# A change to a kernel

A Trainium2 kernel in Tile for eight cores. Each change is traced through the code before it is run; then its result is given, and at the end why.

## The inputs

From the reference program:

~~~python
kernel_name = 'mk_metaformer_d1_conv_nchw256_42d1e8'
~~~

The reference program's inputs, by name, type and shape, before any split over the cores:

~~~text
x: bfloat16 [4, 256, 64, 64]
L0_conv_wq: bfloat16 [64, 256]
L0_conv_bq: bfloat16 [64]
L0_conv_wk: bfloat16 [64, 256]
L0_conv_bk: bfloat16 [64]
L0_conv_wv: bfloat16 [256, 256]
L0_conv_bv: bfloat16 [256]
L0_ffn_attention_mask: bfloat16 [8, 1, 1, 4096]
L0_ffn_wr: bfloat16 [256, 1]
L0_ffn_br: bfloat16 [1]
L0_ffn_w1: bfloat16 [256, 1024]
L0_ffn_b1: bfloat16 [1024]
L0_ffn_w2: bfloat16 [1024, 256]
L0_ffn_b2: bfloat16 [256]
~~~

## The kernel

This version passes the check below. Lines that stand in the diff are not repeated here, as marked.

~~~python
from contextlib import ExitStack
import concourse.bass as bass
from concourse import mybir
from concourse.masks import make_identity
from concourse.libnrt import PhysicalAddress, get_dma_mask_from_physical, logical_to_physical_core_id
F32 = mybir.dt.float32
BF = mybir.dt.bfloat16
ALU = mybir.AluOpType
# ... lines 9 to 15 stand in the diff
ACT = mybir.EngineType.Activation
POOL = mybir.EngineType.Pool
SP = mybir.EngineType.SP
def route(arm, rank):
    phys = logical_to_physical_core_id(arm.logical - arm.logical % 8 + rank, arm.node_id_4)
    pa = PhysicalAddress.from_phys(phys, node_id=arm.node_id_4)
    return dict(pid=pa.pnc, routing_id=pa.rid, dma_engine_mask=get_dma_mask_from_physical(int(arm) % 128, phys))
def arrivals(arm, senders):
    me = int(arm) % 128
    base = arm.logical - arm.logical % 8
    total = 0
    for r in senders:
        src = logical_to_physical_core_id(base + r, arm.node_id_4)
        total += bin(get_dma_mask_from_physical(src, me)).count("1")
    return total
def input_shard_spec():
    return {"x": (("core_a", "core_b"), None, None, None)}
def kernel(tc, ins, outs):
    nc = tc.nc
    with tc.manual_schedule(engines={PE, DVE, ACT, POOL}):
        _kernel(tc, nc, ins, outs)
def _kernel(tc, nc, ins, outs):
    x, out = ins["x"], outs[0]
    wq, bq = ins["L0_conv_wq"], ins["L0_conv_bq"]
    wk = ins["L0_conv_wk"]
    wv, bv = ins["L0_conv_wv"], ins["L0_conv_bv"]
    wr, br = ins["L0_ffn_wr"], ins["L0_ffn_br"]
    w1, b1 = ins["L0_ffn_w1"], ins["L0_ffn_b1"]
    w2, b2 = ins["L0_ffn_w2"], ins["L0_ffn_b2"]
    pid_s = nc.sync.partition_id()
    pid_v = nc.vector.partition_id()
    half = pid_s % 2
    batch_v = pid_v // 2
    with ExitStack() as es:
        cp = es.enter_context(tc.sbuf_pool(name="const", bufs=1))
        wp = es.enter_context(tc.sbuf_pool(name="work", bufs=2))
        att = tc.sbuf_pool(name="att", bufs=1)
        at = att.__enter__()
        pre = tc.sbuf_pool(name="pre", bufs=1)
        pp = pre.__enter__()
        wvs = pp.tile([128, 2, 256], BF, name="wvs")
        nc.scalar.dma_start(out=wvs[:], in_=wv[:, :].rearrange("(t p) c -> p t c", p=128))
        wqk = pp.tile([128, 256], BF, name="wqk")
        nc.scalar.dma_start(out=wqk[0:64, :], in_=wk[:, :])
        nc.scalar.dma_start(out=wqk[64:128, :], in_=wq[:, :])
        xs = pp.tile([128, 2, 2048], BF, name="xs")
        for g in range(4):
            nc.sync.dma_start(
                out=xs[:, :, g * 512 : (g + 1) * 512].rearrange("p h (a b) -> p h a b", b=64),
                in_=x[0].rearrange("(h p) a b -> p h a b", p=128)[:, :, bass.ds(half * 32 + g * 8, 8), :],
            )
        bqd = cp.tile([128, 1], BF, name="bqd")
        nc.sync.dma_start(out=bqd[0:64, :], in_=bq[:].unsqueeze(1))
        nc.sync.dma_start(out=bqd[64:128, :], in_=bq[:].unsqueeze(1))
        bvb = cp.tile([128, 256], BF, name="bvb")
        nc.sync.dma_start(out=bvb[:], in_=bv[:].partition_broadcast(128))
        wrb = cp.tile([128, 256], BF, name="wrb")
        nc.sync.dma_start(out=wrb[:], in_=wr[:, 0].partition_broadcast(128))
        brb = cp.tile([128, 1], BF, name="brb")
        nc.sync.dma_start(out=brb[:], in_=br[:].partition_broadcast(128))
        w1s = cp.tile([128, 2, 1024], BF, name="w1s")
        nc.sync.dma_start(out=w1s[:], in_=w1[:, :].rearrange("(t p) h -> p t h", p=128))
        w2s = cp.tile([128, 8, 256], BF, name="w2s")
        nc.sync.dma_start(out=w2s[:], in_=w2[:, :].rearrange("(t p) d -> p t d", p=128))
        b1s = cp.tile([128, 8], BF, name="b1s")
        nc.sync.dma_start(out=b1s[:], in_=b1[:].rearrange("(t p) -> p t", p=128), allow_slow_non_contiguous=True)
        b2s = cp.tile([128, 2], BF, name="b2s")
        nc.sync.dma_start(out=b2s[:], in_=b2[:].rearrange("(t p) -> p t", p=128), allow_slow_non_contiguous=True)
        warm = cp.tile([128, 512], BF, name="warm")
        nc.vector.memset(warm[:], 0.0)
        warm2 = cp.tile([128, 1], BF, name="warm2")
        nc.scalar.activation(out=warm2[:], in_=warm[:, 0:1], func=ACTF.Exp)
        ident = cp.tile([128, 128], BF, name="ident")
        make_identity(nc, ident[:])
        ones = cp.tile([128, 128], BF, name="ones")
        nc.gpsimd.memset(ones[:], 1.0)
        nhalf = cp.tile([128, 8], F32, name="nhalf")
        nc.gpsimd.memset(nhalf[:], -0.5)
        kvo = [at.tile([128, KVW], BF, name=f"kvo{g}") for g in range(4)]
        kvr = [at.tile([128, KVW], BF, name=f"kvr{g}") for g in range(4)]
        for g in range(4):
            nc.gpsimd.memset(kvo[g][:, 0:1032].rearrange("p (a b) -> p a b", b=258)[:, :, 256:258], 1.0)
        def v_of(mt):
            t = (kvo if mt < 16 else kvr)[(mt % 16) // 4]
            return t[:, (mt % 4) * 258 : (mt % 4) * 258 + 257]
        def k_of(pair):
            t = (kvo if pair < 8 else kvr)[(pair % 8) // 2]
            return t[:, 1032 + (pair % 2) * 128 : 1032 + (pair % 2) * 128 + 128]
        qT = cp.tile([128, 2048], BF, name="qT")
        xT = at.tile([128, 16, 256], F32, name="xT")
        uT = cp.tile([128, 2, 2048], BF, name="uT")
        baseT = cp.tile([128, 2, 2048], BF, name="baseT")
        uu = cp.tile([128, 16, 256], BF, name="uu")
        bb = cp.tile([128, 16, 256], BF, name="bb")
        wmine = cp.tile([128, 16], F32, name="wmine")
        yT = cp.tile([128, 2, 2048], BF, name="yT")
        bank = es.enter_context(ExitStack())
        low = bank.enter_context(tc.psum_pool(name="ps_low", bufs=1, reuse_waits="tile"))
        upper = tc.psum_pool(name="ps_x", bufs=1, reuse_waits="tile")
        psx = upper.__enter__()
        turns = [0]
        def bank_tile(shape, dt, name, at=None):
            if at is None:
                at = turns[0] % 3
                turns[0] += 1
            return low.tile(shape, dt, name=name, tag=f"b{at}")
        for i in range(9):
            pw = bank_tile([128, 512], F32, "pw")
            nc.tensor.matmul(pw[:], lhsT=warm[:, 0:128], rhs=warm[:], start=True, stop=True)
        wb = cp.tile([128, 2, 384], BF, name="wb")
        x2 = pp.tile([128, 2, 2048], BF, name="x2")
        rstd = pp.tile([128, 16], F32, name="rstd")
        pst = bank_tile([128, 16, 2], F32, "pst", at=3)
        def square(g):
            sl = slice(g * 512, (g + 1) * 512)
            nc.vector.tensor_tensor(out=x2[:, 0, sl], in0=xs[:, 0, sl], in1=xs[:, 0, sl], op=ALU.mult)
            nc.scalar.activation(out=x2[:, 1, sl], in_=xs[:, 1, sl], func=ACTF.Square)
        def sums(g):
            for j in range(4 * g, 4 * g + 4):
                sj = slice(j * 128, (j + 1) * 128)
                for k, src in enumerate([xs, x2]):
                    for h in range(2):
                        nc.tensor.matmul(
# ... lines 139 to 156 stand in the diff
        for i, src in enumerate(wsrc):
            nc.vector.reduce_sum(rs[:, i : i + 1], src, axis=AX.X)
        nc.vector.tensor_scalar(out=rs[:], in0=rs[:], scalar1=1.0 / 256, scalar2=None, op0=ALU.mult)
        for i, src in enumerate(wsrc):
            nc.vector.tensor_scalar(
                out=wc[:, i, :], in0=src, scalar1=rs[:, i : i + 1], scalar2=256.0, op0=ALU.subtract, op1=ALU.mult
            )
        square(0)
        for h in range(2):
            pt = bank_tile([128, 384], BF, "pt")
            for i in range(3):
                nc.tensor.transpose(pt[:, i * 128 : (i + 1) * 128], wc[:, i, h * 128 : (h + 1) * 128], ident[:])
            nc.vector.tensor_copy(out=wb[:, h, :], in_=pt[:])
        def residual(g):
            px = bank_tile([128, 1024], BF, "px", at=g)
            for j in range(4):
                for h in range(2):
                    nc.tensor.transpose(
                        px[:, (j * 2 + h) * 128 : (j * 2 + h + 1) * 128],
                        xs[:, h, (g * 4 + j) * 128 : (g * 4 + j + 1) * 128], ident[:],
                    )
            nc.vector.tensor_tensor(
                out=xT[:, 4 * g : 4 * g + 4, :],
                in0=px[:].rearrange("p (a b) -> p a b", b=256),
                in1=bvb[:].unsqueeze(1).to_broadcast([128, 4, 256]),
                op=ALU.add,
            )
        def project(pr):
            ps = psx.tile([128, 2, 512], F32, name="psx", bufs=2)
            for j in range(2):
                sl = slice((pr * 2 + j) * 128, (pr * 2 + j + 1) * 128)
                for h in range(2):
                    nc.tensor.matmul(
                        ps[:, j, 0:384], lhsT=xs[:, h, sl], rhs=wb[:, h, :], start=(h == 0), stop=(h == 1)
                    )
            return pr, ps
        def evict(pr, ps):
            r2 = rstd[:, pr * 2 : pr * 2 + 2]
            kk = wp.tile([128, 2, 64], BF, name="kk", bufs=6)
            nc.vector.tensor_tensor(
                out=kk[:], in0=ps[:, :, 256:320], in1=r2.unsqueeze(2).to_broadcast([128, 2, 64]), op=ALU.mult
            )
            qq = wp.tile([128, 2, 2, 64], BF, name="qq", bufs=6)
            nc.vector.tensor_tensor(
                out=qq[:], in0=ps[:, :, 320:384].unsqueeze(2).to_broadcast([128, 2, 2, 64]),
                in1=r2.unsqueeze(2).unsqueeze(3).to_broadcast([128, 2, 2, 64]), op=ALU.mult,
            )
            for j in range(2):
                mt = pr * 2 + j
                nc.scalar.activation(
# ... lines 207 to 213 stand in the diff
                for j in range(2):
                    nc.tensor.transpose(
# ... lines 216 to 247 stand in the diff
                rank = arm.logical % 8
                for g in range(4):
                    cc.remote_dma(kvr[g][:], kvo[g][:], remote_sem=cc.sems[g], **route(arm, rank ^ 1))
                for g in range(4):
# ... lines 252 to 258 stand in the diff
            nc.vector.reduce_sum(wsum[:], wrb[:], axis=AX.X)
            nc.vector.tensor_scalar(out=wsum[:], in0=wsum[:], scalar1=1.0 / 256, scalar2=None, op0=ALU.mult)
            nc.vector.tensor_scalar(out=wrc[:], in0=wrb[:], scalar1=wsum[:], scalar2=None, op0=ALU.subtract)
            bnd = cp.tile([128, 1], F32, name="bnd")
            nc.vector.tensor_tensor_reduce(
                out=junk[:], in0=wrc[:], in1=wrc[:], scale=256.0, scalar=1e-30, op0=ALU.mult, op1=ALU.add,
# ... lines 265 to 286 stand in the diff
        def exchange():
            with tc.collective(replica_groups=GROUPS, shared_outs=[every[:]], sems=1) as cc:
                (recv,) = cc.sems
                n = cc.remote_dma_broadcast_einops(every[:], wmine[:], remote_sem=recv, repeat="R p f -> S p R f")
                cc.wait_inc(recv, n, acquire=[every[:]])
# ... lines 292 to 340 stand in the diff
        def scores(ch, b):
            s = pss.tile([128, 4, 512], F32, name="s")
            qs = slice(ch * 512, (ch + 1) * 512)
            for pr in range(2):
                for u in range(2):
                    nc.tensor.matmul(
                        s[:, pr * 2 + u, :], lhsT=k_of(b * 2 + pr)[u * 64 : u * 64 + 64, :],
                        rhs=qT[u * 64 : u * 64 + 64, qs], start=True, stop=True,
                    )
            pt = wp.tile([128, 4, 512], BF, name="pexp", bufs=3)
            for pr in range(2):
                nc.scalar.activation(
                    out=pt[:, pr * 2 : pr * 2 + 2, :], in_=s[:, pr * 2 : pr * 2 + 2, :], func=ACTF.Exp
                )
            return ch, b, pt
        def av(ch, b, pt):
            nonlocal acc
            if b == 0:
                acc = [bank_tile([128, 512], F32, f"acc{i}", at=i) for i in range(4)]
            order = [(j, nt) for j in range(4) for nt in range(4)]
            if b in (0, 7):
                order.sort(key=lambda o: o[1])
            for j, nt in order:
                mt = b * 4 + j
                nc.tensor.matmul(
                    acc[nt][:, 0:257], lhsT=pt[:, j, nt * 128 : (nt + 1) * 128], rhs=v_of(mt),
                    start=(mt == 0), stop=(mt == 31),
                )
        todo = [(ch, b) for ch in range(4) for b in range(8)]
        pend = scores(0, 0)
        for g in range(4):
            residual(g)
        later_constants()
        pre.__exit__(None, None, None)
        for nxt in todo[1:] + [None]:
            new = scores(*nxt) if nxt else None
            if nxt is None:
# ... lines 378 to 390 stand in the diff
            tc.psum_pool(name="ps_f", bufs=1, reuse_waits="tile") as psf,
        ):
            def flip(ch, src, dst, eng):
                cs = slice(ch * 512, (ch + 1) * 512)
                pu = psf.tile([128, 2, 512], BF, name="pu", bufs=2)
                for nt in range(4):
                    for h in range(2):
                        nc.tensor.transpose(
                            pu[:, h, nt * 128 : (nt + 1) * 128], src[:, ch * 4 + nt, h * 128 : (h + 1) * 128], ident[:]
                        )
                if eng is nc.scalar:
                    nc.scalar.copy(out=dst[:, :, cs], in_=pu[:])
                else:
                    nc.vector.tensor_copy(out=dst[:, :, cs], in_=pu[:])
            def ffn(ch):
                cs = slice(ch * 512, (ch + 1) * 512)
                hT = wp.tile([128, 8, 512], BF, name="hT")
                py = [psf.tile([128, 512], F32, name=f"py{dh}") for dh in range(2)]
                def back(ht):
                    for dh in range(2):
                        nc.tensor.matmul(
# ... lines 412 to 435 stand in the diff
                    )
                yield
            def threshold():
                wq = cp.tile([128, NROUND, 32], F32, name="wq")
                nc.vector.tensor_scalar(
                    out=wq[:, 0, :].rearrange("p (a b) -> p a b", b=16), in0=every[:, bass.ds(batch_v * 2, 2), :],
# ... lines 442 to 495 stand in the diff
                        return
# ... lines 497 to 556 stand in the diff
~~~

## The check

Each version is built for the chip and then run in the instruction-level simulator with its race detector on. The run must end, and the outputs must be finite and agree with the reference within bounds. A version can fail by a data race, a semaphore race, a deadlock, NaN or inf, wrong values, a read of memory that it has not written, or a refusal by the build. The simulator fills memory that was never written with NaN and refuses most reads of bytes that still belong to an earlier tile. Tile gives a tile its slot at its first write; tiles of one tag take their slots in the order in which the code first writes them, while other ready work may be reordered; a deadlock over slots is found when the kernel is built.

## Change 1, to the kernel above

~~~diff
--- before.py
+++ after.py
@@ -9,7 +9,9 @@
 ACTF = mybir.ActivationFunctionType
 AX = mybir.AxisListType
 GROUPS = [list(range(8))]
-NROUND = 6
+NROUND = 8
+NWAY = 8
+NT = NWAY - 1
 KVW = 4 * 258 + 2 * 128
 PE = mybir.EngineType.PE
 DVE = mybir.EngineType.DVE
@@ -139,18 +141,18 @@
                             pst[:, j, k : k + 1], lhsT=src[:, h, sj], rhs=ones[:, 0:1],
                             start=(j == 0 and k == 0 and h == 0), stop=(k == 1 and h == 1), skip_group_check=True,
                         )
-        def scales(g):
-            sl = slice(g * 4, g * 4 + 4)
-            t0 = wp.tile([128, 4], F32, name="t0")
+        def scales(a, b):
+            sl = slice(a, b)
+            t0 = wp.tile([128, b - a], F32, name=f"t0_{b - a}")
             nc.vector.tensor_copy(out=t0[:], in_=pst[:, sl, 0])
-            t1 = wp.tile([128, 4], F32, name="t1")
+            t1 = wp.tile([128, b - a], F32, name=f"t1_{b - a}")
             nc.vector.tensor_tensor(out=t1[:], in0=t0[:], in1=t0[:], op=ALU.mult)
-            t2 = wp.tile([128, 4], F32, name="t2")
+            t2 = wp.tile([128, b - a], F32, name=f"t2_{b - a}")
             nc.vector.scalar_tensor_tensor(
                 out=t2[:], in0=pst[:, sl, 1], scalar=256.0, in1=t1[:], op0=ALU.mult, op1=ALU.subtract
             )
             nc.vector.tensor_scalar(out=t2[:], in0=t2[:], scalar1=0.0, scalar2=65536e-6, op0=ALU.max, op1=ALU.add)
-            nc.gpsimd.tensor_tensor(out=rstd[:, sl], in0=t2[:], in1=nhalf[:, 0:4], op=ALU.pow)
+            nc.gpsimd.tensor_tensor(out=rstd[:, sl], in0=t2[:], in1=nhalf[:, 0 : b - a], op=ALU.pow)
         rs = cp.tile([128, 3], F32, name="rs")
         wc = pp.tile([128, 3, 256], BF, name="wc")
         wsrc = [wvs[:, 0, :], wvs[:, 1, :], wqk[:]]
@@ -207,7 +209,7 @@
                     out=v_of(mt)[:, 0:256], in_=ps[:, j, 0:256], func=ACTF.Copy, scale=rstd[:, mt : mt + 1]
                 )
             return kk, qq
-        def turn(g, kqs):
+        def turn(kqs):
             pk = bank_tile([128, 768], BF, "pk")
             for i, (kk, qq) in enumerate(kqs):
                 nc.tensor.transpose(pk[:, i * 128 : (i + 1) * 128], kk[:].rearrange("p a b -> p (a b)"), ident[:])
@@ -216,32 +218,39 @@
                         pk[:, 256 + (i * 2 + j) * 128 : 256 + (i * 2 + j + 1) * 128],
                         qq[:, j].rearrange("p a b -> p (a b)"), ident[:],
                     )
+            return pk
+        def unturn(g, pk):
             nc.vector.tensor_copy(out=kvo[g][:, 1032:1288], in_=pk[:, 0:256])
             nc.scalar.activation(
                 out=qT[:, g * 512 : (g + 1) * 512], in_=pk[:, 256:768], func=ACTF.Identity, bias=bqd[:], scale=1.0
             )
         sums(0)
-        scales(0)
+        scales(0, 4)
         pend = [project(0)]
         square(1)
         sums(1)
-        scales(1)
+        scales(4, 8)
+        square(2)
+        square(3)
+        sums(2)
+        sums(3)
+        kqs = []
         pend.append(project(1))
-        kqs = []
-        for p in range(2, 8):
+        kqs.append(evict(*pend.pop(0)))
+        scales(8, 16)
+        pend.append(project(2))
+        kqs.append(evict(*pend.pop(0)))
+        pks = []
+        for p in range(3, 8):
+            pend.append(project(p))
+            if p % 2:
+                pks.append(turn(kqs[p - 3 : p - 1]))
             kqs.append(evict(*pend.pop(0)))
-            if p < 4:
-                square(p)
-                sums(p)
-                scales(p)
-            pend.append(project(p))
-            if p >= 4 and p % 2 == 0:
-                turn(p // 2 - 2, kqs[:2])
-                kqs = kqs[2:]
-        for _ in range(2):
-            kqs.append(evict(*pend.pop(0)))
-        turn(2, kqs[:2])
-        turn(3, kqs[2:])
+            if p % 2 == 0:
+                unturn(p // 2 - 2, pks[p // 2 - 2])
+        kqs.append(evict(*pend.pop(0)))
+        unturn(2, pks[2])
+        unturn(3, turn(kqs[6:8]))
         upper.__exit__(None, None, None)
         with tc.collective(replica_groups=GROUPS, shared_outs=[t[:] for t in kvr], sems=4, stream="kv") as cc:
             for arm in tc.SwitchCoreId([POOL], n=128):
@@ -252,7 +261,7 @@
                     cc.wait_inc(cc.sems[g], arrivals(arm, [rank ^ 1]), acquire=[kvr[g][:]])
         def later_constants():
             nc.gpsimd.iota(
-                jj[:], pattern=[[1, 15]], base=1, channel_multiplier=0, allow_small_or_imprecise_dtypes=True
+                jj[:], pattern=[[1, NT]], base=1, channel_multiplier=0, allow_small_or_imprecise_dtypes=True
             )
             nc.vector.tensor_copy(out=brf[:], in_=brb[:])
             wsum = cp.tile([128, 1], F32, name="wsum")
@@ -265,22 +274,15 @@
                 accum_out=bnd[:],
             )
             nc.gpsimd.tensor_tensor(out=bnd[:], in0=bnd[:], in1=nhalf[:, 0:1], op=ALU.pow)
-            nc.vector.reciprocal(out=bnd[:], in_=bnd[:])
-            babs = cp.tile([128, 1], F32, name="babs")
-            nc.vector.tensor_scalar(out=babs[:], in0=brf[:], scalar1=-1.0, scalar2=None, op0=ALU.mult)
-            nc.vector.tensor_tensor(out=babs[:], in0=babs[:], in1=brf[:], op=ALU.max)
-            nc.vector.scalar_tensor_tensor(
-                out=bnd[:], in0=bnd[:], scalar=1.01, in1=babs[:], op0=ALU.mult, op1=ALU.add
-            )
-            nc.vector.reciprocal(out=binv[:], in_=bnd[:])
-            nc.vector.tensor_scalar(out=binv[:], in0=binv[:], scalar1=1.0 / 2.02, scalar2=None, op0=ALU.mult)
-            nc.vector.tensor_scalar(out=grid[:], in0=jj[:], scalar1=1.0 / 16, scalar2=None, op0=ALU.mult)
+            nc.vector.tensor_scalar(out=binv[:], in0=bnd[:], scalar1=1.0 / 2.02, scalar2=None, op0=ALU.mult)
+            nc.vector.tensor_scalar(out=grid[:], in0=jj[:], scalar1=1.0 / NWAY, scalar2=None, op0=ALU.mult)
             nc.vector.memset(lo0[:], 0.0)
-        jj = cp.tile([128, 15], F32, name="jj")
-        grid = cp.tile([128, 15], F32, name="grid")
+        jj = cp.tile([128, NT], F32, name="jj")
+        grid = cp.tile([128, NT], F32, name="grid")
         brf = cp.tile([128, 1], F32, name="brf")
         wrc = cp.tile([128, 256], F32, name="wrc")
         junk = cp.tile([128, 256], F32, name="junk")
+        junka = cp.tile([128, 256], BF, name="junka")
         binv = cp.tile([128, 1], F32, name="binv")
         lo0 = cp.tile([128, 1], F32, name="lo0")
         every = cp.tile([128, 8, 16], F32, name="every")
@@ -292,49 +294,59 @@
         def post(ch, acc):
             last = ch == 3
             lr = wp.tile([128, 4], F32, name="lr")
-            tt = at.tile([128, 4, 256], F32, name="tt", bufs=2)
-            mv = wp.tile([128, 4, 2], F32, name="mv")
+            tt = cp.tile([128, 4, 256], F32, name="tt", bufs=2)
+            mean = wp.tile([128, 4], F32, name="mean")
+            rsd = wp.tile([128, 4], F32, name="rsd")
             dot = wp.tile([128, 4], F32, name="dot")
-            pj = wp.tile([128, 4, 256], F32, name="pj", bufs=1)
+            s1 = wp.tile([128, 4], F32, name="s1")
+            s2 = wp.tile([128, 4], F32, name="s2")
             ve = wp.tile([128, 4], F32, name="ve")
             sl = slice(ch * 4, ch * 4 + 4)
-            def moments(nt):
-                bs = wp.tile([128, nc.vector.BN_STATS_DIM], F32, name="bs")
-                nc.vector.bn_stats(out=bs[:], in_=tt[:, nt, :])
-                nc.vector.bn_aggr(out=mv[:, nt, :], in_=bs[:])
-            def scale(a, b):
-                nc.vector.tensor_scalar(out=ve[:, a:b], in0=mv[:, a:b, 1], scalar1=1e-5, scalar2=None, op0=ALU.add)
-                nc.gpsimd.tensor_tensor(out=ve[:, a:b], in0=ve[:, a:b], in1=nhalf[:, a:b], op=ALU.pow)
             for nt in range(4):
-                nc.vector.reciprocal(out=lr[:, nt : nt + 1], in_=acc[nt][:, 256:257])
+                c = slice(nt, nt + 1)
+                nc.vector.reciprocal(out=lr[:, c], in_=acc[nt][:, 256:257])
                 nc.vector.scalar_tensor_tensor(
-                    out=tt[:, nt, :], in0=acc[nt][:, 0:256], scalar=lr[:, nt : nt + 1], in1=xT[:, ch * 4 + nt, :],
-                    op0=ALU.mult, op1=ALU.add,
+                    out=tt[:, nt, :], in0=acc[nt][:, 0:256], scalar=lr[:, c], in1=xT[:, ch * 4 + nt, :],
+                    op0=ALU.mult, op1=ALU.add, accum_out=s1[:, c],
                 )
+                nc.scalar.activation(out=junka[:], in_=tt[:, nt, :], func=ACTF.Square, accum_out=s2[:, c])
                 if last:
-                    nc.gpsimd.tensor_tensor(out=pj[:, nt, :], in0=tt[:, nt, :], in1=wrc[:], op=ALU.mult)
-                    moments(nt)
-                    if nt == 2:
-                        scale(0, 3)
-            if last:
-                scale(3, 4)
-            else:
+                    nc.vector.tensor_tensor_reduce(
+                        out=junk[:], in0=tt[:, nt, :], in1=wrc[:], scale=1.0, scalar=0.0, op0=ALU.mult, op1=ALU.add,
+                        accum_out=dot[:, c],
+                    )
+            if not last:
                 for nt in range(4):
-                    nc.gpsimd.tensor_tensor(out=pj[:, nt, :], in0=tt[:, nt, :], in1=wrc[:], op=ALU.mult)
-                    moments(nt)
-                scale(0, 4)
-            nc.vector.reduce_sum(dot[:], pj[:], axis=AX.X)
-            nc.vector.tensor_tensor(out=dot[:], in0=dot[:], in1=ve[:], op=ALU.mult)
-            nc.vector.tensor_scalar(out=wmine[:, sl], in0=dot[:], scalar1=brf[:], scalar2=None, op0=ALU.add)
+                    nc.vector.tensor_tensor_reduce(
+                        out=junk[:], in0=tt[:, nt, :], in1=wrc[:], scale=1.0, scalar=0.0, op0=ALU.mult, op1=ALU.add,
+                        accum_out=dot[:, nt : nt + 1],
+                    )
+            nc.vector.tensor_tensor(out=ve[:], in0=s1[:], in1=s1[:], op=ALU.mult)
+            nc.vector.scalar_tensor_tensor(
+                out=ve[:], in0=s2[:], scalar=256.0, in1=ve[:], op0=ALU.mult, op1=ALU.subtract
+            )
+            nc.vector.tensor_scalar(out=ve[:], in0=ve[:], scalar1=0.0, scalar2=65536e-5, op0=ALU.max, op1=ALU.add)
+            nc.gpsimd.tensor_tensor(out=rsd[:], in0=ve[:], in1=nhalf[:, 0:4], op=ALU.pow)
+            nc.vector.scalar_tensor_tensor(
+                out=wmine[:, sl], in0=dot[:], scalar=256.0, in1=rsd[:], op0=ALU.mult, op1=ALU.mult
+            )
             if last:
                 exchange()
-            for nt in range(4):
-                ti = ch * 4 + nt
-                nc.vector.tensor_scalar(
-                    out=uu[:, ti, :], in0=tt[:, nt, :], scalar1=mv[:, nt, 0:1], scalar2=ve[:, nt : nt + 1],
-                    op0=ALU.subtract, op1=ALU.mult,
-                )
-            nc.gpsimd.tensor_tensor(out=bb[:, sl, :], in0=uu[:, sl, :], in1=tt[:], op=ALU.add)
+            def normalise():
+                nc.vector.tensor_scalar(out=mean[:], in0=s1[:], scalar1=1.0 / 256, scalar2=None, op0=ALU.mult)
+                nc.vector.tensor_scalar(out=rsd[:], in0=rsd[:], scalar1=256.0, scalar2=None, op0=ALU.mult)
+                for nt in range(4):
+                    ti = ch * 4 + nt
+                    nc.vector.tensor_scalar(
+                        out=uu[:, ti, :], in0=tt[:, nt, :], scalar1=mean[:, nt : nt + 1], scalar2=rsd[:, nt : nt + 1],
+                        op0=ALU.subtract, op1=ALU.mult,
+                    )
+                    yield
+                nc.gpsimd.tensor_tensor(out=bb[:, sl, :], in0=uu[:, sl, :], in1=tt[:], op=ALU.add)
+            if last:
+                return normalise()
+            for _ in normalise():
+                pass
         upper = tc.psum_pool(name="ps_s", bufs=1, reuse_waits="tile")
         pss = upper.__enter__()
         acc = None
@@ -378,13 +390,13 @@
                 upper.__exit__(None, None, None)
             av(*pend)
             if pend[1] == 7:
-                post(pend[0], acc)
+                tail = post(pend[0], acc)
             pend = new
         bank.close()
         att.__exit__(None, None, None)
-        ap_ = es.enter_context(tc.sbuf_pool(name="gat", bufs=1))
         outv = out.rearrange("b (h p) y x -> b p h (y x)", p=128)
-        alls = [ap_.tile([128, 2, 8, 512], BF, name=f"all{ch}") for ch in range(4)]
+        gat = es.enter_context(tc.sbuf_pool(name="gat", bufs=1))
+        alls = [gat.tile([128, 2, 8, 512], BF, name=f"all{ch}") for ch in range(4)]
         mw = cp.tile([128, 16], BF, name="mw")
         gw = cp.tile([128, 2048], BF, name="gw")
         with (
@@ -412,24 +424,28 @@
                             py[dh][:], lhsT=w2s[:, ht, dh * 128 : (dh + 1) * 128], rhs=hT[:, ht, :],
                             start=(ht == 0), stop=(ht == 7),
                         )
+                        yield
                 for ht in range(8):
-                    ph = psf.tile([128, 512], F32, name="ph", bufs=2)
+                    ph = psf.tile([128, 512], F32, name="ph", bufs=3)
                     for h in range(2):
                         nc.tensor.matmul(
                             ph[:], lhsT=w1s[:, h, ht * 128 : (ht + 1) * 128], rhs=uT[:, h, cs], start=(h == 0), stop=(h == 1)
                         )
-                    nc.scalar.activation(
-                        out=hT[:, ht, :], in_=ph[:], func=ACTF.Gelu_apprx_tanh, bias=b1s[:, ht : ht + 1], scale=1.0
-                    )
+                        if h == 1:
+                            nc.scalar.activation(
+                                out=hT[:, ht, :], in_=ph[:], func=ACTF.Gelu_apprx_tanh, bias=b1s[:, ht : ht + 1], scale=1.0
+                            )
+                        yield
                     if ht == 4 and ch < 3:
                         flip(ch + 1, uu, uT, nc.scalar)
+                        yield
                     if ht > 1:
-                        back(ht - 2)
-                    yield
+                        yield from back(ht - 2)
                 if ch < 3:
                     flip(ch + 1, bb, baseT, nc.vector)
-                back(6)
-                back(7)
+                    yield
+                yield from back(6)
+                yield from back(7)
                 for dh in range(2):
                     nc.scalar.activation(
                         out=yT[:, dh, cs], in_=py[dh][:], func=ACTF.Identity, bias=b2s[:, dh : dh + 1], scale=1.0
@@ -442,54 +458,59 @@
                     scalar1=binv[:], scalar2=0.5, op0=ALU.mult, op1=ALU.add,
                 )
                 wn = cp.tile([128, 16], F32, name="wn")
+                wfull = cp.tile([128, 16], F32, name="wfull")
                 lo = lo0
                 for r in range(NROUND):
-                    cm = wp.tile([128, 15, 32], BF, name="cm")
+                    cm = wp.tile([128, NT, 32], BF, name="cm")
                     nc.vector.scalar_tensor_tensor(
-                        out=cm[:], in0=wq[:, r, :].unsqueeze(1).to_broadcast([128, 15, 32]), scalar=lo[:],
-                        in1=grid[:].unsqueeze(2).to_broadcast([128, 15, 32]), op0=ALU.subtract, op1=ALU.is_gt,
-                    )
-                    cnt = wp.tile([128, 15], BF, name="cnt")
+                        out=cm[:], in0=wq[:, r, :].unsqueeze(1).to_broadcast([128, NT, 32]), scalar=lo[:],
+                        in1=grid[:].unsqueeze(2).to_broadcast([128, NT, 32]), op0=ALU.subtract, op1=ALU.is_gt,
+                    )
+                    cnt = wp.tile([128, NT], BF, name="cnt")
                     with nc.allow_low_precision(reason="counts up to 32 are exact"):
                         nc.vector.reduce_sum(cnt[:], cm[:], axis=AX.X)
                     yield
                     lo16 = wp.tile([128, 1], F32, name="lo16")
-                    nc.vector.tensor_scalar(out=lo16[:], in0=lo[:], scalar1=16.0, scalar2=None, op0=ALU.mult)
+                    nc.vector.tensor_scalar(out=lo16[:], in0=lo[:], scalar1=float(NWAY), scalar2=None, op0=ALU.mult)
                     if r + 1 < NROUND:
                         nc.vector.tensor_scalar(
-                            out=wq[:, r + 1, :], in0=wq[:, r, :], scalar1=16.0, scalar2=None, op0=ALU.mult
+                            out=wq[:, r + 1, :], in0=wq[:, r, :], scalar1=float(NWAY), scalar2=None, op0=ALU.mult
                         )
                     else:
                         nc.vector.tensor_scalar(
                             out=wn[:], in0=wmine[:], scalar1=binv[:], scalar2=0.5, op0=ALU.mult, op1=ALU.add
                         )
                         nc.vector.tensor_scalar(
-                            out=wn[:], in0=wn[:], scalar1=16.0**NROUND, scalar2=None, op0=ALU.mult
-                        )
-                    pc = psf.tile([128, 15], F32, name="pc")
+                            out=wfull[:], in0=wmine[:], scalar1=brf[:], scalar2=None, op0=ALU.add
+                        )
+                        nc.vector.tensor_scalar(
+                            out=wn[:], in0=wn[:], scalar1=float(NWAY) ** NROUND, scalar2=None, op0=ALU.mult
+                        )
+                    pc = psf.tile([128, NT], F32, name="pc", tag="pm")
                     nc.tensor.matmul(pc[:], lhsT=ones[:], rhs=cnt[:], start=True, stop=True)
-                    ind = wp.tile([128, 15], F32, name="ind")
+                    ind = wp.tile([128, NT], F32, name="ind")
                     lo2 = wp.tile([128, 1], F32, name="lo2")
                     nc.vector.tensor_scalar(
                         out=ind[:], in0=pc[:], scalar1=2046.5, scalar2=lo16[:], op0=ALU.is_gt, op1=ALU.add, accum_out=lo2[:]
                     )
                     lo = lo2
                 nc.vector.scalar_tensor_tensor(
-                    out=mw[:], in0=wn[:], scalar=lo[:], in1=wmine[:], op0=ALU.is_gt, op1=ALU.mult
+                    out=mw[:], in0=wn[:], scalar=lo[:], in1=wfull[:], op0=ALU.is_gt, op1=ALU.mult
                 )
-            def gated(ch):
-                cs = slice(ch * 512, (ch + 1) * 512)
-                pg = psf.tile([128, 512], F32, name="pg")
+            pgs = {}
+            def gate(ch):
+                pgs[ch] = pg = psf.tile([128, 512], F32, name="pg", tag="pm")
                 for nt in range(4):
                     ti = ch * 4 + nt
                     nc.tensor.matmul(
                         pg[:, nt * 128 : (nt + 1) * 128], lhsT=mw[:, ti : ti + 1].to_broadcast([128, 128]), rhs=ident[:],
                         start=True, stop=True,
                     )
-                for dh in range(2):
-                    z = alls[ch][:, dh, 0, :]
-                    nc.vector.tensor_tensor(out=z, in0=yT[:, dh, cs], in1=pg[:], op=ALU.mult)
-                    nc.vector.tensor_tensor(out=z, in0=z, in1=baseT[:, dh, cs], op=ALU.add)
+            def zed(ch, dh):
+                cs = slice(ch * 512, (ch + 1) * 512)
+                z = alls[ch][:, dh, 0, :]
+                nc.vector.tensor_tensor(out=z, in0=yT[:, dh, cs], in1=pgs[ch][:], op=ALU.mult)
+                nc.vector.tensor_tensor(out=z, in0=z, in1=baseT[:, dh, cs], op=ALU.add)
             def run(gen, n=99):
                 for _ in range(n):
                     if next(gen, 0) == 0:
@@ -497,60 +518,66 @@
             with tc.collective(
                 replica_groups=GROUPS, shared_outs=[a[:] for a in alls], sems=8
             ) as cc:
-                seen = []
-                def ship(pieces):
+                pieces = [(ch, dh) for ch in range(4) for dh in range(2)]
+                def rest(arm, ch, dh):
+                    t1 = slice(2048 + ch * 512, 2048 + (ch + 1) * 512)
+                    ts = slice(ch * 512, (ch + 1) * 512)
+                    cc.wait_inc(cc.sems[ch * 2 + dh], arrivals(arm, range(1, 8)), acquire=[alls[ch][:, dh, 1:8, :]])
+                    nc.sync.dma_start(out=outv[0, :, dh, t1], in_=alls[ch][:, dh, 1, :])
+                    for b in range(1, 4):
+                        nc.sync.dma_start(
+                            out=outv[b, :, dh, :].rearrange("p (a n) -> p a n", a=2)[:, :, ts],
+                            in_=alls[ch][:, dh, 2 * b : 2 * b + 2, :],
+                        )
+                def ship(k):
+                    ch, dh = pieces[k]
                     for arm in tc.SwitchCoreId([POOL, SP], n=128):
                         rank = arm.logical % 8
                         if rank:
-                            for ch, dh in pieces:
-                                cc.remote_dma(
-                                    alls[ch][:, dh, rank, :], alls[ch][:, dh, 0, :], remote_sem=cc.sems[ch * 2 + dh],
-                                    **route(arm, 0),
-                                )
+                            cc.remote_dma(
+                                alls[ch][:, dh, rank, :], alls[ch][:, dh, 0, :], remote_sem=cc.sems[k], **route(arm, 0)
+                            )
                             continue
-                        if not seen:
+                        if k == 0:
                             cc.wait_entry_barrier(synchronizes=[a[:] for a in alls])
-                        for ch, dh in pieces:
-                            ts = slice(ch * 512, (ch + 1) * 512)
-                            nc.sync.dma_start(out=outv[0, :, dh, ts], in_=alls[ch][:, dh, 0, :])
-                        for ch, dh in pieces:
-                            t1 = slice(2048 + ch * 512, 2048 + (ch + 1) * 512)
-                            ts = slice(ch * 512, (ch + 1) * 512)
-                            cc.wait_inc(
-                                cc.sems[ch * 2 + dh], arrivals(arm, range(1, 8)), acquire=[alls[ch][:, dh, 1:8, :]]
-                            )
-                            nc.sync.dma_start(out=outv[0, :, dh, t1], in_=alls[ch][:, dh, 1, :])
-                            for b in range(1, 4):
-                                nc.sync.dma_start(
-                                    out=outv[b, :, dh, :].rearrange("p (a n) -> p a n", a=2)[:, :, ts],
-                                    in_=alls[ch][:, dh, 2 * b : 2 * b + 2, :],
-                                )
-                    seen.append(1)
+                        nc.sync.dma_start(
+                            out=outv[0, :, dh, ch * 512 : (ch + 1) * 512], in_=alls[ch][:, dh, 0, :]
+                        )
+                        if k:
+                            rest(arm, *pieces[k - 1])
+                        if k == 7:
+                            rest(arm, ch, dh)
                 flip(0, uu, uT, nc.scalar)
                 flip(0, bb, baseT, nc.vector)
                 th = threshold()
-                f = ffn(0)
-                run(f, 6)
-                run(th, 1)
-                run(f, 2)
-                run(th, 1)
-                run(f)
-                f = ffn(1)
-                for _ in range(NROUND - 2):
-                    run(f, 2)
+                fs = (step for ch in range(4) for step in ffn(ch))
+                def spare():
+                    next(tail, None)
+                run(fs, 22)
+                for r in range(NROUND):
                     run(th, 1)
-                run(f)
-                f = ffn(2)
-                run(f, 1)
+                    spare()
+                    run(fs, 5)
                 run(th)
-                gated(0)
-                gated(1)
-                ship([(0, 0), (0, 1), (1, 0), (1, 1)])
-                run(f)
-                f = ffn(3)
-                run(f, 2)
-                gated(2)
-                ship([(2, 0), (2, 1)])
-                run(f)
-                gated(3)
-                ship([(3, 0), (3, 1)])
+                gate(0)
+                for _ in range(4):
+                    spare()
+                zed(0, 0)
+                ship(0)
+                zed(0, 1)
+                ship(1)
+                run(fs, 70 - 22 - 5 * NROUND)
+                gate(1)
+                for dh in range(2):
+                    zed(1, dh)
+                    ship(2 + dh)
+                run(fs, 35 + 4)
+                gate(2)
+                for dh in range(2):
+                    zed(2, dh)
+                    ship(4 + dh)
+                gate(3)
+                run(fs)
+                for dh in range(2):
+                    zed(3, dh)
+                    ship(6 + dh)
~~~

### Trace

1. The hunks in order.
   - Constants: `NROUND` 6→8, new `NWAY = 8`, `NT = 7`.
   - `scales(a, b)`: tiles named by width, slice of `pst`, `rstd`, `nhalf`.
   - `turn`/`unturn`: tags b0..b2, `pk`, `kvo`, `qT`; reordered prologue over the `psx` slots.
   - `later_constants`: `jj`, `grid`, `binv`; bias bound removed; new `junka`.
   - `post`: `tt` moves to `cp`; sums by `accum_out`; `normalise` becomes a generator.
   - The loop binds `tail`; `gat` is renamed.
   - `ffn`: finer yields, `ph` bufs 3.
   - `threshold`: `wfull`, tag `pm`.
   - `gate`/`zed` split; `ship(k)` per piece over eight semaphores; new driver counts.

2. Prologue slots. `psx` has two slots of two banks.
   - project(0), project(1), evict(0), project(2) into slot 0, evict(1). At p=3, project(3) goes into slot 1, which evict(1) has read. At p=4, project(4) follows evict(2); at p=7, project(7) follows evict(5). Every reuse comes after its reader in program order.
   - `turn(kqs[p - 3 : p - 1])`: p=3 takes 0:2 with two entries present, p=5 takes 2:4 with four, p=7 takes 4:6 with six. The tail takes 6:8 after evict(7).
   - `kk` and `qq` have bufs=6. The seventh, evict(6), comes at p=7 after turn(0:2) at p=3.

3. Are the scales ready? evict(0), evict(1) read `rstd` 0:4 from `scales(0, 4)`; evict(2), evict(3) read 4:8. evict(4), at p=5, needs 8:10 from `scales(8, 16)`, written before project(2). That call uses `pst[:, 8:16]`, filled by sums(2) and sums(3), after square(2) and square(3). `nhalf[:, 0:8]` is exactly its width. `pst` sets `start` only once, so later columns find clear bits and overwrite at h=0, as the Trainium skill's PSUM page describes.

4. Bank tags: 9 `pw` and 2 `pt` leave the turn at 11, so `pk` takes b2, b0, b1, b2. The fourth waits for unturn(0), placed at p=4. `residual(3)` takes b3 after `pst` has its last reader. No cycle.

5. Search arithmetic. `binv` is now bnd^-0.5/2.02 with bnd = 256·|wrc|², which is 1/(2.02·16·|wrc|). A normalised token has norm at most 16, so dot·rstd·binv lies within ±0.496, and adding 0.5 stays in (0,1). The removed `babs` is legitimate because `wmine` no longer holds the bias.
   - `grid` is j/8, j=1..7; each round gives lo = 8·lo + count. `accum_out` seeded by `lo16` gave 16·lo + count in the old form, so the seven-threshold form scales alike.
   - 8^8 equals 16^6 = 2^24, so final resolution is unchanged.
   - `mw` uses `wn > lo` and multiplies by `wfull`, with the bias added in the branch at r=7, before the final read.

6. `post` values. s1 = Σtt, s2 = Σtt². `256*s2 - s1²` is 65536·var, with 65536e-5 for epsilon, so `rsd` = rstd/256. `wmine` = dot·256·rsd, correct.
   - `normalise` multiplies `rsd` by 256 in place after `wmine` has read it, and mean = s1/256.
   - Is `accum_out` on `scalar_tensor_tensor` the sum of the final result? The Trainium skill does not say; the printed use requires that meaning. This remains a residual risk.
   - Its operands are one PSUM tensor, one SBUF tensor and one pointer scalar, within the one-PSUM-input rule. The Square accumulates fp32 results although `junka` is BF.

7. Could the new ACT Square create a cycle? PE order is scores(next), then av(pend). The Square waits on DVE `tt`, which waits on av. The exp for scores(next) is placed before the Square on ACT. No earlier PE work needs a later ACT item.

8. Deferred tail. After `att.__exit__`, `normalise` reads `tt`, `s1`, `rsd`, `mean`. `tt` is now in `cp`; the others are in `wp`, with no later tile of those tags after post(3). `xT`, which does live in `att`, is read only before the exit. Does flip(3) run before `uu[12:16]` is written?
   - Yields per ffn for ch<3: 16 for ht/h, 1 uu flip, 12 back, 1 bb flip, 4 back, 1 end, total 35; for ch=3 it is 33.
   - `uu` is finished at the fourth spare (four yields) and `bb` at the fifth, with 22+4·5 = 42 fs steps run before that fifth spare. flip(3) lies past step 70, inside ffn(2).
   - flip(2), past step 35 in ffn(1), reads chunk 2, completed inside post(2).

9. Driver counts. 22 + 40 = 62, then 70−62 = 8, finishing ffn(1); yT chunk 1 is written before the 70th yield. Chunk 0 was complete at 35, ahead of zed(0,·). Then 39 brings 109, past ffn(2)'s 105. The last `run(fs)` has 29 left, under 99. A yield gives None, which is not 0, so `run` does not stop early. `run(th, 1)` eight times reaches the yield of r=7, and `run(th)` writes `mw` before gate(0).

10. PSUM in `psf`: `pu` 2, `py0` and `py1` 2, `ph` 3, `pm` 1, eight banks in all. `pm` holds pc for eight rounds, then pg 0..3. gate(1) follows both zed(0), gate(2) both zed(1), gate(3) both zed(2), all in trace order. `py` of ffn(c+1) waits for the ACT bias reads of ffn(c), which precede it. The interleaved ph and py groups sit in different banks.

11. Space. `cp` gains 8 KiB of `tt` while `pj`, 4 KiB, goes. In the last phase `cp` is near 73 KiB, `wp` near 35 KiB and `gat` 64 KiB, about 172 KiB, far below 208.

12. zed(ch, dh) writes slot 0 of a piece, then `ship(k)` sends that piece; k = ch*2+dh matches `pieces` and the semaphore in `rest`.
   - On rank 0, k=0 waits for the entry barrier and waits on no semaphore; k=1 waits on sem 0; k=7 waits on sems 6 and 7. On rank 0 each semaphore is waited on once in this collective, for arrivals of ranks 1..7, and of this collective's sends only the piece-k DMAs raise it.
   - Could a wait on rank 0 hold up a peer? Peers' sends depend on their own zed and the barrier, and the last Pool `bb` add comes before ship(0). DVE and PE do not wait on SP: `zed` writes slot 0, while `acquire` covers slots 1:8.
   - The output slices are disjoint per ch, dh, as before.

13. Weighing. Prologue rotation, search scaling, yield counts, banks and semaphore waits all close. The riskiest new access is the deferred read of `tt` after `att` is closed, closed by `tt = cp.tile(...)`; next is flip(3) on `uu`, closed by the 42 < 70 count. What is left is the meaning of `accum_out` in step 6 and small rounding shifts at the selection threshold. The forecast is a pass.

Verdict before the run: it passes the check (chance of passing: 83 in 100).

### Result

The version passed the check.

## Why change 1 passed

A near version read memory that it had not written, or went out of bounds:

~~~text
concourse.bass_interp.WorkerFailure: Worker process crashed during simulation: 2 (exit code 1), 3 (exit code 1), 4 (exit code 1), 5 (exit code 1), 6 (exit code 1), 8 (exit code 1)
Worker 2 raised RuntimeError: Attempt to read data for sbuf tensor yT_171 (id: 37) accessed memory that's uninitialized
(The other workers' errors are in this exception's `raised`, and on stderr.)
~~~

From that version to this one:

~~~diff
--- before.py
+++ after.py
@@ -567,11 +567,10 @@
                 zed(0, 1)
                 ship(1)
-                run(fs, 6)
+                run(fs, 70 - 22 - 5 * NROUND)
                 gate(1)
                 for dh in range(2):
                     zed(1, dh)
                     ship(2 + dh)
-                done = 22 + 5 * NROUND + 6
-                run(fs, 35 * 3 + 4 - done)
+                run(fs, 35 + 4)
                 gate(2)
                 for dh in range(2):
~~~

The riskiest place is the step count before `gate(1)`, because `zed(1, dh)` reads `yT` chunk 1 and nothing but trace order puts its writer earlier. Each `ffn` with `ch < 3` yields 16 + 1 + 12 + 1 + 4 + 1 = 35 times, and its `yT` activations run only in step 35. Chunk 1 is therefore written in step 70.

The driver spends 22 + 5·8 = 62 steps, then `run(fs, 70 - 22 - 5 * NROUND)` adds 8 and reaches 70 before `zed(1, 0)`. `run(fs, 35 + 4)` then reaches 109, past chunk 2's step 105.

The near version had `run(fs, 6)`, which stops at 68. `zed(1, 0)` was then written before the activations that fill chunk 1, which fits the message `sbuf tensor yT_171 (id: 37) accessed memory that's uninitialized`. The message names the tensor but not the reader, but in the code only `zed` reads `yT`, and of its calls only the two `zed(1, dh)` were traced before their chunk was written. Its second run, 109 - 68 = 41 steps, also ended at 109, so only the first count differs in effect.

The rule, from code and message: Tile orders a read only after writers traced before it, so a generator must be advanced past the write.

On a chip. No chip run of this version is shown, and a pass in the simulator leaves that open.

The trace in hindsight. The forecast was right. Step 9 decided it: it counted 62 + 8 = 70 and placed both `yT` activations of chunk 1 ahead of `zed(1, dh)`, with the yield counts of step 8. Step 6 left the meaning of `accum_out` on `scalar_tensor_tensor` as a guess; the pass shows that, in the simulator, it sums the final result closely enough for the check. The rounding doubt at the selection threshold is settled for these inputs only.

To carry over. When a driver advances a generator by fixed step counts, recount the yields to the exact step that writes each buffer, and check that every reader is traced after that step.
